# Reordering the second layer's high and low matmuls on the tensor engine, and the semaphores they wait on

A Trainium2 kernel in raw Bass, reviewed for correctness before it was run.

## The reference

~~~python
import numpy as np
import jax
import jax.numpy as jnp
def _softmax(x, axis=-1):
    return jax.nn.softmax(x, axis=axis)
def _gelu(x):
    return jax.nn.gelu(x, approximate=True)
def _silu(x):
    return jax.nn.silu(x)
def _sigmoid(x):
    return jax.nn.sigmoid(x)
def _layernorm(x, axis=-1, eps=1e-05):
    m = jnp.mean(x, axis=axis, keepdims=True)
    v = jnp.var(x, axis=axis, keepdims=True)
    return (x - m) / jnp.sqrt(v + eps)
def _scatter_add(tgt, idx, src, axis=0):
    return tgt.at[idx].add(src)
def _segment_sum(src, seg, n):
    return jax.ops.segment_sum(src, seg, n)
kernel_name = 'mk_gnn_preln_d1_gnn_r32_fc3a4d'
def setup_inputs(seed: int=0):
    np.random.seed(seed)
    _w = jnp.asarray
    def _rec_inputs():
        import jax
        import jax.numpy as jnp
        _gk = jax.random.key(seed)
        x = -0.0003713 + 1 * jax.random.normal(jax.random.fold_in(_gk, 1), (50000, 256), jnp.float32)
        src = jax.random.randint(jax.random.fold_in(_gk, 2), (25000,), 0, 50000, jnp.int32)
        dst = jax.random.randint(jax.random.fold_in(_gk, 3), (25000,), 0, 50000, jnp.int32)
        _o = jnp.argsort(dst, stable=True)
        src = src[_o]
        dst = dst[_o]
        edge_attr_64 = 0.000189758 + 1.00013 * jax.random.normal(jax.random.fold_in(_gk, 11), (25000, 64), jnp.float32)
        return (x, src, dst, edge_attr_64)
    x, src, dst, edge_attr_64 = _rec_inputs()
    def _L0_gnn_setup():
        import jax, jax.numpy as jnp
        import numpy as np
        N_NODES = 50000
        N_EDGES = 25000
        NODE_DIM = 256
        EDGE_DIM = 64
        HIDDEN = 512
        OUT_DIM = 256
        key = jax.random.key(seed)
        ks = jax.random.split(key, 6)
        node_features = jax.random.normal(ks[0], (N_NODES, NODE_DIM), dtype=jnp.float32)
        edge_index = jax.random.randint(ks[1], (2, N_EDGES), 0, N_NODES, dtype=jnp.int64)
        edge_features = jax.random.normal(ks[2], (N_EDGES, EDGE_DIM), dtype=jnp.float32)
        in_dim = EDGE_DIM + NODE_DIM
        W1 = jax.random.normal(ks[3], (in_dim, HIDDEN), dtype=jnp.float32) * (1.0 / np.sqrt(in_dim))
        b1 = jnp.zeros((HIDDEN,), dtype=jnp.float32)
        W2 = jax.random.normal(ks[4], (HIDDEN, OUT_DIM), dtype=jnp.float32) * (1.0 / np.sqrt(HIDDEN))
        b2 = jnp.zeros((OUT_DIM,), dtype=jnp.float32)
        return {'node_features': node_features, 'edge_index': edge_index, 'edge_features': edge_features, 'W1': W1, 'b1': b1, 'W2': W2, 'b2': b2}
    _L0_gnn_all = _L0_gnn_setup()
    _L0_gnn_in = {k: v for k, v in _L0_gnn_all.items() if k in ('W1', 'b1', 'W2', 'b2')}
    del _L0_gnn_all
    return {'x': x, 'src': src, 'dst': dst, 'edge_attr_64': edge_attr_64, 'L0_gnn_W1': _L0_gnn_in['W1'], 'L0_gnn_b1': _L0_gnn_in['b1'], 'L0_gnn_W2': _L0_gnn_in['W2'], 'L0_gnn_b2': _L0_gnn_in['b2']}
def reference(x, src, dst, edge_attr_64, L0_gnn_W1, L0_gnn_b1, L0_gnn_W2, L0_gnn_b2):
    import jax
    import jax.numpy as jnp
    def _L0_gnn_ref(node_features, edge_index, edge_features, W1, b1, W2, b2):
        import jax, jax.numpy as jnp
        import numpy as np
        N_NODES = 50000
        N_EDGES = 25000
        NODE_DIM = 256
        EDGE_DIM = 64
        HIDDEN = 512
        OUT_DIM = 256
        tgt = edge_index[1]
        agg = jax.ops.segment_sum(edge_features, tgt, num_segments=N_NODES)
        counts = jax.ops.segment_sum(jnp.ones((edge_features.shape[0],), edge_features.dtype), tgt, num_segments=N_NODES)
        agg = agg / jnp.maximum(counts, 1.0)[:, None]
        combined = jnp.concatenate([agg, node_features], axis=1)
        h = jax.nn.relu(combined @ W1 + b1)
        out = h @ W2 + b2
        return out
    edge_index = jnp.stack([src, dst])
    h = jnp.maximum(_layernorm(x, axis=-1), 0.0)
    x = x + _L0_gnn_ref(h, edge_index, edge_attr_64, L0_gnn_W1, L0_gnn_b1, L0_gnn_W2, L0_gnn_b2)
    return x
_drawn_inputs = setup_inputs
def setup_inputs(seed=0):
    import zlib
    import numpy as np
    out = dict(_drawn_inputs(seed))
    spreads = {'L0_gnn_b1': (0.0, 0.1), 'L0_gnn_b2': (0.0, 0.1)}
    factors = {}
    for name, (base, spread) in spreads.items():
        noise = np.random.default_rng([zlib.crc32(name.encode()), seed]).standard_normal(out[name].shape)
        drawn = base * np.exp(spread * noise) if base else spread * noise
        out[name] = jnp.asarray(drawn.astype(out[name].dtype))
    for name, factor in factors.items():
        out[name] = (out[name] * factor).astype(out[name].dtype)
    return out
~~~

## The kernel before

This version passed the check below.

Parts that the change does not touch are left out, as marked.

~~~python
from contextlib import ExitStack
import concourse.bass as bass
from concourse import mybir
ALU = mybir.AluOpType
ACT = mybir.ActivationFunctionType
AX_X = mybir.AxisListType.X
F32 = mybir.dt.float32
F32R = mybir.dt.float32r
BF16 = mybir.dt.bfloat16
F16 = mybir.dt.float16
I32 = mybir.dt.int32
U32 = mybir.dt.uint32
P = 128
SUB = 4
TILE = SUB * P
EPS = 1e-5
def past(eng, sem, value):
    if not isinstance(value, int) or value > 0:
        eng.wait_ge(sem, value)
def build(nc, x, src, dst, edge_attr, w1, b1, w2, b2, out):
    N, D = x.shape
    E, DE = edge_attr.shape
    H = w1.shape[1]
    CD, CH = D // P, H // P
    assert w1.shape[0] == DE + D and w2.shape == (H, D) and 2 * DE == P and CD == 2 and CH == 4
    QP = 32
    QN = P // QP
    QF = D // QN
    MOVED = 16 * QN
    assert QF == CD * QP
    TILES = -(-N // TILE)
    LAST = N - (TILES - 1) * TILE
    FULL, PART = LAST // P, LAST % P
    GROUPS = FULL + 1
    assert TILES % 2 == 0 and 0 < FULL < SUB - 1 and PART
    EP, GR = 125, 20
    ER_ = E // EP
    GP = ER_ // GR
    assert EP * GP * GR == E
    KS = SUB + 1
    CAP = E - P
    HALO = P
    EVEN = EP // 16 * 16
    WIDE = ER_ + 2 * HALO
    SLOTS = E // EP
    NQ = 16
    BLOCKS = N // (EP * NQ)
    assert BLOCKS * EP * NQ == N
    with ExitStack() as ctx:
        def sb(name, shape, dt=F32):
            return ctx.enter_context(nc.sbuf_tensor(name, shape, dt))
        def ps(name, shape, dt=F32):
            return ctx.enter_context(nc.psum_tensor(name, shape, dt))
        def sem(name):
            return ctx.enter_context(nc.semaphore(name))
# ... lines 56 to 66 left out
        ab_raw = sb("ab_raw", [P, H])
        w2_raw = sb("w2_raw", [P, CH, D])
        w1_hi = sb("w1_hi", [P, CD, H], F32R)
        w1_lo = sb("w1_lo", [P, CD, H], F32R)
        wa_hi = sb("wa_hi", [P, H], F32R)
        wb_lo = sb("wb_lo", [P, H], F32R)
        ab_hi = sb("ab_hi", [P, H], F32R)
        w2_both = sb("w2_both", [P, CH, 2, D], F32R)
        dst_w = sb("dst_w", [EP, WIDE], I32)
        dst_f = sb("dst_f", [EP, WIDE])
# ... lines 77 to 92 left out
        X = [sb(f"X{b}", [P, SUB, D]) for b in range(2)]
        XB = [sb(f"XB{b}", [P, SUB, D]) for b in range(2)]
        O = [sb(f"O{b}", [P, SUB, D]) for b in range(2)]
        HN = [sb(f"HN{b}", [P, SUB, D]) for b in range(2)]
        HQ = [sb(f"HQ{b}", [P, SUB * QN, QF]) for b in range(2)]
# ... lines 98 to 103 left out
        ER = [sb(f"ER{b}", [P, SUB, DE]) for b in range(2)]
        DT = [sb(f"DT{b}", [P, SUB, 2]) for b in range(2)]
        share = [sb(f"share{b}", [P, SUB]) for b in range(2)]
        rel = [sb(f"rel{b}", [P, SUB]) for b in range(2)]
        ES = [sb(f"ES{b}", [P, SUB, DE]) for b in range(2)]
        E_both = [sb(f"E_both{b}", [P, SUB, 2, DE], F32R) for b in range(2)]
        OH = [sb(f"OH{b}", [P, SUB, P], F32R) for b in range(2)]
        HT = sb("HT", [P, CD, TILE])
        HT_hi = [sb(f"HT_hi{b}", [P, CD, TILE], F32R) for b in range(2)]
        HT_lo = [sb(f"HT_lo{b}", [P, CD, TILE], F32R) for b in range(2)]
        QA = sb("QA", [P, TILE], F32R)
        QB = sb("QB", [P, TILE], F32R)
        beside = sb("beside", [P, 48])
        H1_hi = sb("H1_hi", [P, CH, TILE], F32R)
        H1_lo = sb("H1_lo", [P, CH, TILE], F32R)
        g_dst = sb("g_dst", [EP, 1], I32)
        g_dstf = sb("g_dstf", [EP, 1])
# ... lines 121 to 134 left out
        g_sums_dram = nc.dram_tensor("g_sums_dram", (N + EP, DE + 1), F32).ap()
        g_means_dram = nc.dram_tensor("g_means_dram", (N, DE), F32).ap()
        g_tab_dram = nc.dram_tensor("g_tab_dram", (N, 2), F32).ap()
        table_dram = nc.dram_tensor("table_dram", (E, 2), F32).ap()
        PA = ps("PA", [P, TILE])
        PS = ps("PS", [P, 2, 256])
        P1 = [ps(f"P1{i}", [P, TILE]) for i in range(4)]
        P2 = [ps(f"P2{i}", [P, 2 * D]) for i in range(2)]
        def bank(m):
            return P1[(m + 2) % CH]
        def out_bank(j):
            return (P2 + P1)[j]
# ... lines 147 to 205 left out
        s_l1 = sem("s_l1")
        s_1hi = sem("s_1hi")
        s_1lo = sem("s_1lo")
        s_l2 = sem("s_l2")
        s_half = sem("s_half")
# ... lines 211 to 490 left out
        def _(act):
# ... lines 492 to 510 left out
            def transposed_high(t, b, cs=range(CD)):
                past(act, s_l1, CH * (t - 1))
                for c in cs:
                    act.wait_ge(s_th, 2 * t + c + 1)
                    act.activation(HT_hi[b][:, c, :], turned(t, c), ACT.Copy).then_inc(s_hhi, 1)
            def means_high(t):
                past(act, s_l1, CH * t)
                act.wait_ge(s_sum, t + 1)
                act.activation(QB[0:DE, :], PA[0:DE, :], ACT.Copy).then_inc(s_qhi, 1)
                act.wait_ge(s_qhi, 2 * t + 1)
                act.activation(QA[0:DE, :], QB[0:DE, :], ACT.Copy).then_inc(s_qhi, 1)
            def hidden_high(t, ms=range(CH)):
                for m in ms:
                    act.wait_ge(s_l1, CH * t + m + 1)
                    if m == 0:
                        past(act, s_l2, SUB * t)
                    act.activation(H1_hi[:, m, nodes(t)], bank(m)[:, nodes(t)], ACT.Relu).then_inc(s_1hi, 1)
            act.wait_ge(s_dst, 32)
            act.activation(dst_f[:, HALO:HALO + ER_], dst_w[:, HALO:HALO + ER_], ACT.Copy).then_inc(s_turned, 1)
# ... lines 530 to 579 left out
        def _(dve):
# ... lines 581 to 622 left out
            def transposed_low(t, b):
                for c in range(CD):
                    dve.wait_ge(s_hhi, 2 * t + c + 1)
                    if c == 0:
                        past(dve, s_l1, CH * (t - 1))
                    dve.tensor_tensor(HT_lo[b][:, c, :], turned(t, c), HT_hi[b][:, c, :], ALU.subtract).then_inc(s_hlo, 1)
            def means_low(t):
                dve.wait_ge(s_qhi, 2 * t + 1)
                dve.tensor_tensor(QA[DE:P, :], PA[0:DE, :], QB[0:DE, :], ALU.subtract).then_inc(s_qpart, 1)
                dve.wait_ge(s_qpart, t + 1)
                dve.tensor_tensor(QA[DE:P, 0:P], PA[DE:P, 0:P], QA[DE:P, 0:P], ALU.add).then_inc(s_qlo, 1)
            def hidden_low(t, m):
                dve.wait_ge(s_1hi, CH * t + m + 1)
                dve.scalar_tensor_tensor(out=H1_lo[:, m, nodes(t)], in0=bank(m)[:, nodes(t)], scalar=0.0,
                                         in1=H1_hi[:, m, nodes(t)],
                                         op0=ALU.max, op1=ALU.subtract).then_inc(s_1lo, 1)
            def residual(t, b, j):
                dve.wait_ge(s_l2, SUB * t + j + 1)
                if j == 0:
                    dve.wait_ge(s_xb, t + 1)
                    past(dve, s_out[b], 16 * (t // 2) if isinstance(t, int) else 8 * t - 8 * b)
                some = slice(0, min(P, nodes(t).stop - j * P))
                dve.tensor_tensor(XB[b][some, j, :], out_bank(j)[some, D:2 * D], XB[b][some, j, :],
                                  ALU.add).then_inc(s_half, 1)
                dve.wait_ge(s_half, SUB * t + j + 1)
                dve.tensor_tensor(O[b][some, j, :], out_bank(j)[some, 0:D], XB[b][some, j, :], ALU.add).then_inc(s_fin, 1)
            def step(t, b, later=True, latest=True):
                hidden_low(t, 0)
                if latest:
                    stat(t + 2, b, (0, 1))
                hidden_low(t, 1)
                if latest:
                    stat(t + 2, b, (2, 3))
                hidden_low(t, 2)
                if latest:
                    aggregate(t + 2, b)
                if later:
                    transpose(t + 1, 1 - b, 0)
                hidden_low(t, 3)
                if later:
                    transpose(t + 1, 1 - b, 1)
                    transposed_low(t + 1, 1 - b)
                if latest:
                    onehot(t + 2, b)
                residual(t, b, 0)
                if later:
                    means_low(t + 1)
                for j in groups(t)[1:]:
                    residual(t, b, j)
            dve.wait_ge(s_const, 6)
            dve.wait_ge(s_alike, 1)
            dve.tensor_tensor_scan(ahead[:, 0:HALO + ER_], alike[:, 0:HALO + ER_], alike[:, 0:HALO + ER_], 0.0,
                                   ALU.mult, ALU.add).then_inc(s_runs, 1)
            dve.tensor_tensor_scan(behind[:, WIDE - 2:HALO - 1:-1], alike[:, WIDE - 1:HALO:-1],
                                   alike[:, WIDE - 1:HALO:-1], 0.0, ALU.mult, ALU.add).then_inc(s_runs, 1)
            dve.wait_ge(s_runs, 2)
            dve.scalar_tensor_tensor(out=table[:, :, 1], in0=ahead[:, HALO:HALO + ER_], scalar=1.0,
                                     in1=behind[:, HALO:HALO + ER_], op0=ALU.add, op1=ALU.add).then_inc(s_table, 1)
            dve.tensor_reduce(least[:], rise[:, HALO:HALO + ER_], AX_X, ALU.min).then_inc(s_srch, 1)
            dve.wait_ge(s_srch, 2)
            dve.tensor_scalar(fall[:], least[:], 0.0, None, ALU.is_lt).then_inc(s_fall, 1)
            ranks = found[0:1, 0:KS * TILES].rearrange("p (t k) -> p t k", k=KS)
            dve.wait_ge(s_ranks, 1)
            dve.scalar_tensor_tensor(out=reach[:], in0=ranks[:, :, 1:KS], scalar=1.0,
                                     in1=rank_f[:].rearrange("p (t k) -> p t k", k=KS)[:, :, 0:SUB],
                                     op0=ALU.mult, op1=ALU.subtract).then_inc(s_srch, 1)
            dve.wait_ge(s_srch, 3)
            dve.tensor_reduce(longest[:], reach[:].rearrange("p t k -> p (t k)"), AX_X, ALU.max).then_inc(s_srch, 1)
            stat(1, 1, range(SUB))
            aggregate(1, 1)
            transposed_low(0, 0)
            dve.wait_ge(s_srch, 4)
            dve.wait_ge(s_fallen, 1)
            dve.scalar_tensor_tensor(out=flag_i[:], in0=longest[:], scalar=float((P - GR) // GR), in1=PA[0:1, 0:1],
                                     op0=ALU.is_gt, op1=ALU.add).then_inc(s_start, 1)
            dve.wait_ge(s_start, 1)
            flag = dve.value_load(flag_i[0:1, 0:1], min_val=0, max_val=1 << 20)
            with dve.If(flag != 0):
                dve.wait_ge(s_const, 12)
                dve.wait_ge(s_starti, 1)
                dve.wait_ge(s_win[0], 128)
                dve.tensor_scalar(start_i[:], thresholds[0:1].rearrange("p t k -> p (t k)"), float(P), float(N - P),
                                  ALU.mult, ALU.min).then_inc(s_gst, 1)
                with dve.Fori(0, SLOTS) as i:
                    dve.wait_ge(s_gin, 32 * i + 32)
                    dve.tensor_copy(g_dstf[:], g_dst[:]).then_inc(s_gv, 1)
                    dve.wait_ge(s_gv, 9 * i + 1)
                    dve.tensor_scalar(g_row[:], iota_row[0:EP, 0:EP], 0.0, g_dstf[:], ALU.mult, ALU.add).then_inc(s_gv, 1)
                    dve.wait_ge(s_gp, 2 * i + 1)
                    dve.tensor_scalar(g_same[:], PA[0:EP, 0:EP], g_dstf[:], None, ALU.is_equal).then_inc(s_gv, 1)
                    dve.tensor_scalar(g_earlier[:], iota_row[0:EP, 0:EP], part_id[0:EP, :], None, ALU.is_lt).then_inc(s_gv, 1)
                    dve.wait_ge(s_gv, 9 * i + 4)
                    dve.tensor_tensor(g_earlier[:], g_earlier[:], g_same[:], ALU.mult).then_inc(s_gv, 1)
                    dve.wait_ge(s_gv, 9 * i + 5)
                    dve.tensor_reduce(g_count[:], g_earlier[:], AX_X, ALU.max).then_inc(s_gv, 1)
                    dve.scalar_tensor_tensor(out=g_move[:], in0=part_id[0:EP, :], scalar=float(N), in1=g_dstf[:],
                                             op0=ALU.add, op1=ALU.subtract).then_inc(s_gv, 1)
                    dve.wait_ge(s_gv, 9 * i + 7)
                    dve.scalar_tensor_tensor(out=g_idx[:], in0=g_move[:], scalar=g_count[:], in1=g_dstf[:],
                                             op0=ALU.mult, op1=ALU.add).then_inc(s_gv, 1)
                    dve.wait_ge(s_gold, 16 * i + 16)
                    dve.wait_ge(s_gp, 2 * i + 2)
                    dve.tensor_tensor(g_new[:], g_old[:], PS[0:EP, 0, 0:DE + 1], ALU.add).then_inc(s_gv, 1)
                with dve.Fori(0, BLOCKS) as i:
                    dve.wait_ge(s_gn, 16 * i + 16)
                    dve.tensor_scalar(g_cnt[:], g_blk[:, :, DE:DE + 1], 1.0, None, ALU.max).then_inc(s_gnv, 1)
                    dve.wait_ge(s_gnv, 3 * i + 1)
                    dve.reciprocal(g_rcp[:], g_cnt[:]).then_inc(s_gnv, 1)
                    dve.wait_ge(s_gnv, 3 * i + 2)
                    dve.tensor_tensor(g_mean[:], g_blk[:, :, 0:DE], g_rcp[:].to_broadcast([EP, NQ, DE]),
                                      ALU.mult).then_inc(s_gnv, 1)
                dve.wait_ge(s_again, 128)
            def onehot(t, b):
                dve.wait_ge(s_rel, t + 1)
                past(dve, s_sum, t - 1)
                for j in range(SUB):
                    dve.tensor_scalar(OH[b][:, j, :], iota_row[:], rel[b][:, j:j + 1], None,
                                      ALU.is_equal).then_inc(s_oh, 1)
            dve.wait_ge(s_const, 12)
            ends(0, 0)
            onehot(0, 0)
            stat(2, 0, range(SUB))
            aggregate(2, 0)
            means_low(0)
            transposed_low(1, 1)
            hidden_low(0, 0)
            hidden_low(0, 1)
            ends(1, 1)
            hidden_low(0, 2)
            hidden_low(0, 3)
            onehot(1, 1)
            means_low(1)
            for j in range(SUB):
                residual(0, 0, j)
            ends(2, 0)
            onehot(2, 0)
            hidden_low(1, 0)
            hidden_low(1, 1)
            transpose(2, 0, 0)
            hidden_low(1, 2)
            transpose(2, 0, 1)
            hidden_low(1, 3)
            stat(3, 1, range(SUB))
            aggregate(3, 1)
            transposed_low(2, 0)
            means_low(2)
            residual(1, 1, 0)
            residual(1, 1, 1)
            ends(3, 1)
            onehot(3, 1)
            residual(1, 1, 2)
            residual(1, 1, 3)
            with dve.Fori(1, TILES // 2 - 1) as i:
                for h in range(2):
                    step(2 * i + h, h)
            step(TILES - 2, 0, latest=False)
            step(TILES - 1, 1, later=False, latest=False)
        @block.tensor
        def _(pe):
            found = PS[:].rearrange("p a b -> p (a b)")
            pe.wait_ge(s_const, 3)
            for g in range(GP):
                pe.wait_ge(s_below, g + 1)
                last = pe.matmul(found[0:1, 0:KS * TILES], ones_bf[0:EP, :], below[:, g, :], start=(g == 0),
                                 stop=(g == GP - 1))
            last.then_inc(s_found, 1)
            def edge_means(t, b):
                pe.wait_ge(s_oh, SUB * t + SUB)
                pe.wait_ge(s_elo, t + 1)
                past(pe, s_qhi, 2 * t)
                past(pe, s_qlo, t)
                pe.matmul(PA[:, 0:P], E_both[b][:, 0, :, :].rearrange("p a d -> p (a d)"), OH[b][:, 0, :],
                          start=True, stop=True)
                for k in groups(t)[1:]:
                    cols = slice(k * P, (k + 1) * P)
                    pe.matmul(PA[0:DE, cols], E_both[b][:, k, 0, :], OH[b][:, k, :], start=(k == 1), stop=False)
                    last = pe.matmul(PA[0:DE, cols], E_both[b][:, k, 1, :], OH[b][:, k, :], start=False,
                                     stop=(k == groups(t)[-1]))
                last.then_inc(s_sum, 1)
            def layer1_nodes(t, b, m):
                if m == 0:
                    pe.wait_ge(s_hlo, 2 * t + 2)
                if m >= 2:
                    past(pe, s_fin, SUB * (t - 1) + m + 1)
                cols = slice(m * P, (m + 1) * P)
                for c in range(CD):
                    pe.matmul(bank(m)[:, nodes(t)], w1_hi[:, c, cols], HT_hi[b][:, c, nodes(t)], start=(c == 0), stop=False)
                    pe.matmul(bank(m)[:, nodes(t)], w1_hi[:, c, cols], HT_lo[b][:, c, nodes(t)], start=False, stop=False)
                    pe.matmul(bank(m)[:, nodes(t)], w1_lo[:, c, cols], HT_hi[b][:, c, nodes(t)], start=False, stop=False)
            def layer1_means(t, m):
                if m == 0:
                    pe.wait_ge(s_qlo, t + 1)
                    pe.wait_ge(s_qhi, 2 * t + 2)
                cols = slice(m * P, (m + 1) * P)
                pe.matmul(bank(m)[:, nodes(t)], wa_hi[:, cols], QA[:, nodes(t)], start=False, stop=False)
                pe.matmul(bank(m)[:, nodes(t)], wb_lo[:, cols], QB[:, nodes(t)], start=False, stop=True).then_inc(s_l1, 1)
            def layer2(t):
                for j, ms in ((0, (0, 1, 2)), (1, (0, 1, 2)), (0, (3,)), (1, (3,)), (2, (0, 1, 2, 3)), (3, (0, 1, 2, 3))):
                    if j not in groups(t):
                        continue
                    rows = slice(j * P, min((j + 1) * P, nodes(t).stop))
                    some = slice(0, rows.stop - rows.start)
                    for m in ms:
                        if j == 0:
                            pe.wait_ge(s_1lo, CH * t + m + 1)
                        pe.matmul(out_bank(j)[some, :], H1_hi[:, m, rows], w2_both[:, m, :, :].rearrange("p a d -> p (a d)"),
                                  start=(m == 0), stop=False)
                        last = pe.matmul(out_bank(j)[some, 0:D], H1_lo[:, m, rows], w2_both[:, m, 0, :],
                                         start=False, stop=(m == CH - 1))
                    if m == CH - 1:
                        last.then_inc(s_l2, 1)
                    if (j, ms) == (1, (3,)) and isinstance(t, int) and t < 2:
                        edge_means(t + 1, 1 - t)
            def step(t, b, later=True):
                for m in range(CH):
                    if not (isinstance(t, int) and t == 0):
                        layer1_nodes(t, b, m)
                    layer1_means(t, m)
                    if m == 1 and later and not (isinstance(t, int) and t < 2):
                        edge_means(t + 1, 1 - b)
                if isinstance(t, int) and t == 0:
                    pe.wait_ge(s_whi, 4)
                    pe.wait_ge(s_wlo, 2)
                layer2(t)
            pe.wait_ge(s_const, 12)
            for _ in range(9):
                pe.matmul(bank(0)[:, 0:SUB * TILES], ident[:], base[:].rearrange("p t k -> p (t k)"), start=True, stop=True)
            def turn(t):
                for j in range(SUB):
                    pe.wait_ge(s_ln, SUB * t + j + 1)
                    for c in range(CD):
                        last = pe.transpose(P2[c][:, j * P:(j + 1) * P], HN[t][:, j, c * P:(c + 1) * P], ident[:])
                        if j == SUB - 1:
                            last.then_inc(s_th, 1)
            turn(0)
            pe.wait_ge(s_fall, 1)
            pe.matmul(PA[0:1, 0:1], ones_f[0:EP, :], fall[:], start=True, stop=True).then_inc(s_fallen, 1)
            pe.wait_ge(s_whi, 1)
            for c in range(CD):
                pe.wait_ge(s_hhi, c + 1)
                for m in range(CH):
                    pe.matmul(bank(m)[:], w1_hi[:, c, m * P:(m + 1) * P], HT_hi[0][:, c, :], start=(c == 0), stop=False)
            pe.wait_ge(s_start, 1)
            flag = pe.value_load(flag_i[0:1, 0:1], min_val=0, max_val=1 << 20)
            with pe.If(flag != 0):
                with pe.Fori(0, SLOTS) as i:
                    pe.wait_ge(s_gv, 9 * i + 2)
                    pe.transpose(PA[0:EP, 0:EP], g_row[:], ident[0:EP, 0:EP]).then_inc(s_gp, 1)
                    pe.wait_ge(s_gv, 9 * i + 3)
                    pe.matmul(PS[0:EP, 0, 0:DE + 1], g_same[:], g_edges[:], start=True, stop=True).then_inc(s_gp, 1)
            pe.wait_ge(s_wlo, 1)
            for c in range(CD):
                for m in range(CH):
                    pe.matmul(bank(m)[:], w1_lo[:, c, m * P:(m + 1) * P], HT_hi[0][:, c, :], start=False, stop=False)
            pe.wait_ge(s_hlo, 2)
            turn(1)
            edge_means(0, 0)
            for c in range(CD):
                for m in range(CH):
                    pe.matmul(bank(m)[:], w1_hi[:, c, m * P:(m + 1) * P], HT_lo[0][:, c, :], start=False, stop=False)
            pe.wait_ge(s_ones, 1)
            pe.wait_ge(s_wblo, 1)
            pe.wait_ge(s_whi, 5)
            step(0, 0)
            step(1, 1)
            with pe.Fori(1, TILES // 2 - 1) as i:
                for h in range(2):
                    step(2 * i + h, h)
            step(TILES - 2, 0)
            step(TILES - 1, 1, later=False)
_INS = ["x", "src", "dst", "edge_attr_64", "L0_gnn_W1", "L0_gnn_b1", "L0_gnn_W2", "L0_gnn_b2"]
def kernel(**inputs):
    import numpy as _np
    import concourse.bacc as _bacc
    from concourse import mybir as _mybir
    from concourse.bass_utils import run_bass_kernel_spmd as _run
    nc = _bacc.Bacc("TRN2", target_bir_lowering=False, num_devices=1)
    arrays, args = {}, []
    for name in _INS:
        a = _np.ascontiguousarray(inputs[name])
        arrays[f"in_{name}_dram"] = a
        args.append(nc.dram_tensor(f"in_{name}_dram", a.shape, _mybir.dt.from_np(a.dtype), kind="ExternalInput").ap())
    shape = arrays["in_x_dram"].shape
    args.append(nc.dram_tensor("out_0_dram", shape, _mybir.dt.float32, kind="ExternalOutput").ap())
    build(nc, *args)
    r = _run(nc, [arrays], core_ids=[0])
    return r.results[0]["out_0_dram"]
~~~

## The change

The second layer multiplies the rounded-high part of the hidden activations (`H1_hi`) and the low remainder (`H1_lo`) with `w2_both`, accumulating both into one PSUM bank per group of 128 nodes. The high part is ready as soon as ScalarE has written it, one VectorE instruction before the low part. The change issues all high matmuls of a pass over a group first, those of group 0 each gated on `s_1hi`. The low matmuls follow, gated on `s_1lo`, so TensorE starts layer 2 sooner and VectorE's subtraction is hidden behind the high products.

~~~diff
--- before.py
+++ after.py
@@ -823,11 +823,14 @@
                     rows = slice(j * P, min((j + 1) * P, nodes(t).stop))
                     some = slice(0, rows.stop - rows.start)
                     for m in ms:
                         if j == 0:
-                            pe.wait_ge(s_1lo, CH * t + m + 1)
+                            pe.wait_ge(s_1hi, CH * t + m + 1)
                         pe.matmul(out_bank(j)[some, :], H1_hi[:, m, rows], w2_both[:, m, :, :].rearrange("p a d -> p (a d)"),
                                   start=(m == 0), stop=False)
+                    for m in ms:
+                        if j == 0:
+                            pe.wait_ge(s_1lo, CH * t + m + 1)
                         last = pe.matmul(out_bank(j)[some, 0:D], H1_lo[:, m, rows], w2_both[:, m, 0, :],
                                          start=False, stop=(m == CH - 1))
                     if m == CH - 1:
                         last.then_inc(s_l2, 1)
~~~

## The check

The check is the build for the chip, then a run in the instruction-level simulator with its race detector on. The run must end, and the outputs must be finite and agree with the reference within bounds. The ways it can end:

A. it passes
B. a data race: two accesses to the same memory (SBUF, PSUM or DRAM) that nothing orders, a PSUM bank conflict among them
C. a semaphore race: a wait that different increments can meet, or an increment or clear that is not ordered with a wait and can change what the wait sees
D. deadlock or hang: instructions wait on each other for ever, whether the build finds the cycle, the simulator stops, or the run times out
E. NaN or inf turns up in an output or on the way
F. wrong values: finite, but they differ from the reference by more than the check allows
G. a read of memory that was never written or still holds another tile's data, or an access out of bounds
H. the build refuses the kernel: no space, an operand or instruction that the hardware rules do not allow, or a check of the builder such as low-precision accumulation
I. the chip stops the program with an error

## The review, before the run

**Operands.** `H1_hi[:, m]` is written by `hidden_high`, which increments `s_1hi` once per m. The new wait `s_1hi >= CH*t+m+1` covers that write. `H1_lo[:, m]` is still read only after `s_1lo >= CH*t+m+1`. Groups 1, 2 and 3 wait on nothing themselves, but the group-0 passes before them reach both counts: 3 after `(0,1,2)` and 4 after `(3,)`. Safe.

**Reuse of H1.** `hidden_high(t, 0)` waits for `s_l2 >= SUB*t`. `hidden_low` follows it through `s_1hi`, so both buffers are free of tile t-1. `last` is still the final low matmul with m = 3, so `s_l2` still follows every read. Safe.

**Accumulation.** Only high m = 0 carries `start=True`, and it writes all 512 columns of the bank. Later high and low matmuls add in another order. `stop` stays on the last low matmul. Numerics differ only in summation order. Safe.

**Counts.** `s_1hi` has one producer, ScalarE, with four increments per tile, the same as `s_1lo`. The new wait adds no cycle, because `hidden_high` depends on `s_l1` and on the previous tile's `s_l2`. Safe.

**Banks P1[0] and P1[1].** `out_bank(2)` is `bank(2)` and `out_bank(3)` is `bank(3)`, which `hidden_low(t, 2)` and `hidden_low(t, 3)` read. Group 2 starts after the group-0 `(3,)` pass has waited for `s_1lo >= CH*t+4`. Safe.

**Banks P2[0] and P2[1] in the steady state.** The old first wait, `s_1lo >= CH*t+1`, also proved that VectorE had finished everything ahead of `hidden_low(t, 0)`. That included the residuals of tile t-1, which read `out_bank(0)` and `out_bank(1)`. For t >= 1 another wait replaces that proof. `layer1_nodes(t, b, 2)` does `past(pe, s_fin, SUB * (t - 1) + m + 1)`, so residuals j = 0, 1, 2 of tile t-1 are done before layer 2. Safe.

**P2[0] at t = 0.** This is the place that deserves the least trust. The first two tiles are transposed on TensorE: `turn(1)` writes `P2[c]`, that is P2[0] and P2[1]. ScalarE reads them in `transposed_high(1, 1)` and VectorE in `transposed_low(1, 1)`. The guard `pe.wait_ge(s_hlo, 2)` ahead of `turn(1)` confirms that VectorE reads P2 through `turned`.

VectorE's order is `means_low(0)`, `transposed_low(1, 1)`, `hidden_low(0, 0)`. In the old code `s_1lo >= 1` came from `hidden_low(0, 0)`, so it proved both P2 reads finished before `layer2(0)` overwrote P2[0].

The new first matmul of `layer2(0)`, j = 0 and m = 0, writes all of P2[0] after only `s_1hi >= 1`. TensorE's other waits since `turn(1)` do not cover the read:
- `s_qlo >= 1` comes from `means_low(0)`, which precedes `transposed_low(1, 1)`.
- `s_qhi >= 2`, `s_oh >= 4`, `s_elo >= 1`, `s_ones`, `s_wblo`, `s_whi` and `s_wlo` concern means, edges and weights.
- `s_hlo >= 4` is waited for only in `layer1_nodes(1, 1, 0)`, after `layer2(0)`.
- The `s_fin` wait is skipped, since step 0 calls no `layer1_nodes`.

`hidden_high(0, 0)` itself waits on `s_l1 >= 1`, and its shown code waits on nothing from VectorE. So the VectorE read of P2[0], `turned(1, 0)` minus `HT_hi[1]`, and TensorE's start matmul on the same bank are unordered. VectorE may well be finished in time, since four `layer1_means` pairs intervene, but no semaphore says so. On the chip, the Trainium skill's PSUM page says two engines on one bank and quadrant at once raise a collision. P2[1] is safe, because j = 1 comes after `s_1lo >= 3`.

The remaining doubt is the omitted ScalarE and GpSimd code. A wait there on `s_hlo >= 3` before `hidden_high(0, 0)` or the last weight split would close the gap, but nothing shown needs one.

Chances: A 16%, B 77%, C 2%, D 1%, E 0.5%, F 2%, G 0.5%, H 0.5%, I 0.5%.

Forecast: B

## The result

The version failed with a data race.

~~~text
PsumBankConflict: PSUM bank conflict (core 0): PE WRITE(P20) and the earlier DVE READ(P20) both use PSUM bank 6, partitions 0-31, and nothing orders them: the earlier instruction is DVE instruction #58 and engine PE is only synchronized with DVE instructions through #57. Two engines may not access one 2048-byte PSUM bank within the same 32-partition quadrant at the same time, reads included and whether or not their bytes overlap (here partitions 0-127 on DVE and 0-127 on PE): the bank is one single-ported RAM per partition and the hardware does not arbitrate. On trn2 the NEFF runs to completion and NRT reports TRAINIUM_NC_ERROR_TYPE_PSUM_COLLISION (NRT_EXEC_COMPLETED_WITH_ERR, code 1004), a colliding read can return corrupted data and a colliding Activation or DVE write is mostly dropped; measured for every pairing of a PE write, an Activation read or write and a DVE read or write in one block, clean across quadrants and across banks. Order the two with a semaphore wait, or put them on different banks. (neuron-cc's scheduler fences such pairs, in a pass concourse does not run; Tile serializes the accesses to each PSUM bank.)
Prior Instruction I-2234 : DVE TensorTensor wait:S[s_hhi]>=3 out=[dt.float32r@HT_lo1_set:[[1024, 128], [1, 512]]] in=[dt.float32@P20_set:[[512, 128], [1, 512]], dt.float32r@HT_hi1_set:[[1024, 128], [1, 512]]] op=AluOpType.subtract  update:S[s_hlo]++1
Current Instruction I-2764 :  PE Matmult wait:S[s_1hi]>=1 out=[dt.float32@P20_set:[[512, 128], [1, 512]]] in=[dt.float32r@w2_both_set:[[2048, 128], [1, 512]], dt.float32r@H1_hi_set:[[2048, 128], [1, 128]]] start_tensor_calc=True stop_tensor_calc=False tile_size=(128, 128) tile_position=(0, 0) 
~~~

## The repair

A later version passed the same check. Against the failing version:

~~~diff
--- before.py
+++ after.py
@@ -840,18 +840,19 @@
                 for m in range(CH):
                     if not (isinstance(t, int) and t == 0):
                         layer1_nodes(t, b, m)
                     layer1_means(t, m)
                     if m == 1 and later and not (isinstance(t, int) and t < 2):
                         edge_means(t + 1, 1 - b)
                 if isinstance(t, int) and t == 0:
                     pe.wait_ge(s_whi, 4)
                     pe.wait_ge(s_wlo, 2)
+                    pe.wait_ge(s_hlo, 4)
                 layer2(t)
             pe.wait_ge(s_const, 12)
             for _ in range(9):
                 pe.matmul(bank(0)[:, 0:SUB * TILES], ident[:], base[:].rearrange("p t k -> p (t k)"), start=True, stop=True)
             def turn(t):
                 for j in range(SUB):
                     pe.wait_ge(s_ln, SUB * t + j + 1)
                     for c in range(CD):
                         last = pe.transpose(P2[c][:, j * P:(j + 1) * P], HN[t][:, j, c * P:(c + 1) * P], ident[:])
~~~

## Why

**The fault.** The change replaces the first wait of layer 2, `pe.wait_ge(s_1lo, CH * t + m + 1)`, with `pe.wait_ge(s_1hi, CH * t + m + 1)` ahead of the high matmuls. As far as operands go this is enough, because those matmuls read only `H1_hi` and `w2_both`. The old wait also did a second job that no line states. It ordered TensorE behind VectorE's earlier reads of the output bank.

At tile 0 the output bank P2[0], `P20` in the message, still holds a transposed block of tile 1. The order on each engine is:

- TensorE: `turn(1)` writes P2[0] and P2[1]. Then come `edge_means(0, 0)`, more layer-1 products and `step(0, 0)`, which ends in `layer2(0)`.
- VectorE: `means_low(0)`, then `transposed_low(1, 1)`, then `hidden_low(0, 0)`.

**The two instructions named.** The prior one is a VectorE subtract with `wait:S[s_hhi]>=3`. In `transposed_low` the wait is `2 * t + c + 1`, and t = 1, c = 0 gives 3. It reads all of `P20` and writes `HT_lo1`. The current one is a matmul with `wait:S[s_1hi]>=1`. In `layer2` the wait is `CH * t + m + 1`, and t = 0, m = 0 gives 1. It starts a group and writes 512 columns, the whole bank.

**Why nothing orders them.** Before the change, `s_1lo >= 1` came from `hidden_low(0, 0)`, which follows `transposed_low(1, 1)` on VectorE. After it, `s_1hi` comes from ScalarE, and `hidden_high(0)` waits for `s_l1`, a TensorE count.

TensorE's latest news of VectorE is then `s_qlo >= 1`, awaited in `layer1_means(0, 0)`. The second instruction of `means_low(0)` raises it, and in code order that one stands directly before the subtract. This fits the message: PE is synchronized through #57, and the reader is #58.

From tile 1 on, `past(pe, s_fin, SUB * (t - 1) + m + 1)` in `layer1_nodes` covers the previous tile's reads of P2. Tile 0 skips `layer1_nodes`, so it has no such wait.

**The repair.** It adds one line, `pe.wait_ge(s_hlo, 4)`, just before `layer2(t)` for t = 0. `transposed_low(0, 0)` raises `s_hlo` to 2 and `transposed_low(1, 1)` raises it to 3 and 4. `layer2(0)` therefore writes P2 only after both VectorE reads have finished.

This cures the hazard and does not merely silence the check, since the waited count belongs to the reads in question. It adds no cycle: the old `s_1lo >= 1` wait at the same place already waited for `transposed_low(1, 1)`, and that version passed. The repaired version passed. The reordered loops and the `s_1hi` wait were left as they were, so they are not wrong in themselves.

A wait for 3 would cover the P2[0] read. `layer2(0)` first writes P2[1] after group 0 has waited for `s_1lo >= 3`, which lies behind the read of P2[1] too. That smaller wait was not run.

**Not settled.** ScalarE also reads P2 in `transposed_high(1, 1)`. Its call order is left out, so the page does not show whether `s_1hi >= 1` already covered that read. With the repair it is covered, because `transposed_low` waits for `s_hhi`. Nor is it shown how close in time the two named instructions run.

## On a chip

It can do harm, if VectorE is still reading when TensorE arrives; no timing is shown. By the Trainium skill's PSUM page, two engines on one bank and quadrant at once raise a collision error (status 1004) and can give the reader wrong data. By the code, a VectorE read that came later still would take layer-2 sums in place of tile 1's transposed features and spoil `HT_lo[1]`.

## The review in hindsight

The review forecast B and named the pair that the tool reported: the VectorE read of P2[0] in `transposed_low(1, 1)` against the first high matmul of `layer2(0)`.

The deciding step was to ask what else the removed wait had proved: "In the old code `s_1lo >= 1` came from `hidden_low(0, 0)`, so it proved both P2 reads finished before `layer2(0)` overwrote P2[0]." It then went through TensorE's remaining waits one by one. It noticed that the `s_fin` wait, which covers later tiles, is skipped at tile 0, and it found `s_hlo >= 4` awaited only after `layer2(0)`. The repair waits for exactly that count in front of `layer2(0)`.

One gap is real but small. The review says that ScalarE reads P2 in `transposed_high(1, 1)`, yet it never says what orders that read against the new matmul. The call order is left out of the page, so this should have been marked as open.

## What to carry to other kernels

When a wait is moved or replaced by an earlier semaphore, list everything the old count proved about the signalling engine's program order, including reads of the output bank by instructions ahead of the producer. Matching the new wait to the operands alone is not enough.
Check the first trips apart from the steady state: here `s_fin` protected the banks from tile 1 on, but tile 0 skipped that wait and its bank had a different earlier reader.
For PSUM, check by bank and quadrant, and count an unordered read by another engine as a conflict.
